# Masked-key term of attention: weights multiplied into the suffix values on GpSimd, then one identity matmul per query tile

A Trainium2 kernel in raw Bass, reviewed for correctness before it was run.

## The reference

~~~python
import numpy as np
import jax
import jax.numpy as jnp
def _softmax(x, axis=-1):
    return jax.nn.softmax(x, axis=axis)
def _gelu(x):
    return jax.nn.gelu(x, approximate=True)
def _silu(x):
    return jax.nn.silu(x)
def _sigmoid(x):
    return jax.nn.sigmoid(x)
def _layernorm(x, axis=-1, eps=1e-05):
    m = jnp.mean(x, axis=axis, keepdims=True)
    v = jnp.var(x, axis=axis, keepdims=True)
    return (x - m) / jnp.sqrt(v + eps)
def _scatter_add(tgt, idx, src, axis=0):
    return tgt.at[idx].add(src)
def _segment_sum(src, seg, n):
    return jax.ops.segment_sum(src, seg, n)
kernel_name = 'mk_prb_d1_jaxref_r4_a417ac'
def setup_inputs(seed: int=0):
    np.random.seed(seed)
    _w = jnp.asarray
    def _L0_attn_setup():
        import jax, jax.numpy as jnp
        import numpy as np
        D_MODEL = 256
        N_HEAD = 16
        HEAD_DIM = D_MODEL // N_HEAD
        key = jax.random.key(seed)
        k1, k2, k3 = jax.random.split(key, 3)
        x = jax.random.normal(k1, (2, 512, D_MODEL), dtype=jnp.float32)
        w_in = jax.random.normal(k2, (3 * D_MODEL, D_MODEL), dtype=jnp.float32) * (1.0 / np.sqrt(D_MODEL))
        w_out = jax.random.normal(k3, (D_MODEL, D_MODEL), dtype=jnp.float32) * (1.0 / np.sqrt(D_MODEL))
        return {'x': x, 'w_in': w_in, 'w_out': w_out}
    _L0_attn_in = _L0_attn_setup()
    def _L0_ffn_setup():
        import jax, jax.numpy as jnp
        import numpy as np
        DIM = 256
        def _reference_tuple_inner(x, W_r, W_k, W_v, mu_r, mu_k):
            B, T, C = x.shape
            x_prev = jnp.concatenate([jnp.zeros((B, 1, C), x.dtype), x[:, :-1, :]], axis=1)
            xr = mu_r * x + (1.0 - mu_r) * x_prev
            xk = mu_k * x + (1.0 - mu_k) * x_prev
            r = jax.nn.sigmoid(jnp.einsum('btc,dc->btd', xr, W_r))
            k = jnp.einsum('btc,dc->btd', xk, W_k)
            k_act = jnp.square(jax.nn.relu(k))
            out = r * jnp.einsum('btc,dc->btd', k_act, W_v)
            new_state = x[:, -1, :]
            return (out, new_state)
        key = jax.random.key(seed)
        ks = jax.random.split(key, 6)
        B, T, C = (8, 512, DIM)
        x = jax.random.normal(ks[0], (B, T, C), dtype=jnp.float32)
        s = 1.0 / np.sqrt(C)
        W_r = jax.random.uniform(ks[1], (C, C), jnp.float32, -s, s)
        W_k = jax.random.uniform(ks[2], (C, C), jnp.float32, -s, s)
        W_v = jax.random.uniform(ks[3], (C, C), jnp.float32, -s, s)
        mu_r = jax.random.uniform(ks[4], (C,), jnp.float32)
        mu_k = jax.random.uniform(ks[5], (C,), jnp.float32)
        return {'x': x, 'W_r': W_r, 'W_k': W_k, 'W_v': W_v, 'mu_r': mu_r, 'mu_k': mu_k}
    _L0_ffn_in = _L0_ffn_setup()
    _d = {'L0_attn_x': _L0_attn_in['x'], 'L0_attn_w_in': _L0_attn_in['w_in'], 'L0_attn_w_out': _L0_attn_in['w_out'], 'L0_ffn_W_r': _L0_ffn_in['W_r'], 'L0_ffn_W_k': _L0_ffn_in['W_k'], 'L0_ffn_W_v': _L0_ffn_in['W_v'], 'L0_ffn_mu_r': _L0_ffn_in['mu_r'], 'L0_ffn_mu_k': _L0_ffn_in['mu_k']}
    _x0 = _d['L0_attn_x']
    _d['L0_attn_x'] = jax.random.normal(jax.random.fold_in(jax.random.key(seed), 1), (2, 2048, 256), dtype=_x0.dtype)
    del _x0
    return _d
def reference(L0_attn_x, L0_attn_w_in, L0_attn_w_out, L0_ffn_W_r, L0_ffn_W_k, L0_ffn_W_v, L0_ffn_mu_r, L0_ffn_mu_k):
    def _L0_attn_ref(x, w_in, w_out):
        import jax, jax.numpy as jnp
        import numpy as np
        D_MODEL = 256
        N_HEAD = 16
        HEAD_DIM = D_MODEL // N_HEAD
        B, T, D = x.shape
        qkv = jnp.einsum('btd,ed->bte', x, w_in)
        q, k, v = jnp.split(qkv, 3, axis=2)
        def heads(t):
            return t.reshape(B, T, N_HEAD, HEAD_DIM).transpose(0, 2, 1, 3)
        q, k, v = (heads(q), heads(k), heads(v))
        att = jnp.einsum('bhqd,bhkd->bhqk', q, k) / np.sqrt(HEAD_DIM).astype(np.float32)
        causal = jnp.tril(jnp.ones((T, T), dtype=bool))
        att = jnp.where(causal, att, 0.0)
        att = jax.nn.softmax(att, axis=-1)
        out = jnp.einsum('bhqk,bhkd->bhqd', att, v)
        out = out.transpose(0, 2, 1, 3).reshape(B, T, D)
        return jnp.einsum('btd,ed->bte', out, w_out)
    def _L0_ffn_ref(x, W_r, W_k, W_v, mu_r, mu_k):
        import jax, jax.numpy as jnp
        import numpy as np
        DIM = 256
        def _reference_tuple_inner(x, W_r, W_k, W_v, mu_r, mu_k):
            B, T, C = x.shape
            x_prev = jnp.concatenate([jnp.zeros((B, 1, C), x.dtype), x[:, :-1, :]], axis=1)
            xr = mu_r * x + (1.0 - mu_r) * x_prev
            xk = mu_k * x + (1.0 - mu_k) * x_prev
            r = jax.nn.sigmoid(jnp.einsum('btc,dc->btd', xr, W_r))
            k = jnp.einsum('btc,dc->btd', xk, W_k)
            k_act = jnp.square(jax.nn.relu(k))
            out = r * jnp.einsum('btc,dc->btd', k_act, W_v)
            new_state = x[:, -1, :]
            return (out, new_state)
        return _reference_tuple_inner(x, W_r, W_k, W_v, mu_r, mu_k)[0]
    x = L0_attn_x
    xn = _layernorm(x, axis=-1)
    x = x + _L0_attn_ref(xn, L0_attn_w_in, L0_attn_w_out) + _L0_ffn_ref(xn, L0_ffn_W_r, L0_ffn_W_k, L0_ffn_W_v, L0_ffn_mu_r, L0_ffn_mu_k)
    return x
_drawn_inputs = setup_inputs
def setup_inputs(seed=0):
    import zlib
    import numpy as np
    out = dict(_drawn_inputs(seed))
    spreads = {}
    factors = {'L0_ffn_W_r': 3.308, 'L0_ffn_mu_r': 6.652}
    for name, (base, spread) in spreads.items():
        noise = np.random.default_rng([zlib.crc32(name.encode()), seed]).standard_normal(out[name].shape)
        drawn = base * np.exp(spread * noise) if base else spread * noise
        out[name] = jnp.asarray(drawn.astype(out[name].dtype))
    for name, factor in factors.items():
        out[name] = (out[name] * factor).astype(out[name].dtype)
    return out
~~~

## The kernel before

This version passed the check below.

Parts that the change does not touch are left out, as marked.

~~~python
from contextlib import ExitStack
import concourse.bass as bass
from concourse import mybir
F32 = mybir.dt.float32
BF16 = mybir.dt.bfloat16
F32R = mybir.dt.float32r
ALU = mybir.AluOpType
ACT = mybir.ActivationFunctionType
AX_X = mybir.AxisListType.X
P = 128
B, T, C = 2, 2048, 256
H, HD = 16, 16
SCALE = 0.25
EPS = 1e-5
CC = C // P
CH = 512
NCH = T // CH
SUB = CH // P
NT = T // P
GH = 4
NG = H // GH
HW = 32
NEG = -1e30
LOWEST = -3e38
Q_PARTS = (0, 1, 0)
K_PARTS = (0, 0, 1)
ROWS = HD * len(Q_PARTS)
SHIFT_PARTS = 2
KROWS = ROWS + SHIFT_PARTS
HALF = 64
HEAD_AT = (0, 2, 1, 3)
PIECE0 = [SUB * (GH // 2) * u * (u + 1) // 2 for u in range(NCH + 1)]
PIECES = PIECE0[NCH]
AHEAD_FROM = 17
HALVES = 2
TOKEN_STEPS = 12
PIECES_FROM = TOKEN_STEPS + 8
PIECES_UNTIL = B * NCH * TOKEN_STEPS - 2
WEIGHT_AT = {(3, 3): 0, (3, 10): 1, (1, 2): 2, (2, 8): 3}
SV_AT = {(3, 2): 0, (3, 4): 1, (3, 7): 2, (3, 9): 3}
FIRST_SV_AT = {(0, 0): 0, (0, 1): 1, (0, 2): 2, (0, 3): 3}
MAX_STEPS = 4
NORM_STEPS = 4
LAG = 2
NORM_AT = GH * LAG + 1
KT0 = [SUB * u * (u + 1) // 2 for u in range(NCH + 1)]
KTILES = KT0[NCH]
SLOTS = KTILES * GH
OUT_AT = {**{(2, 8 + k): k for k in range(4)}, **{(3, k): 4 + k for k in range(16)}}
OUTS = B * NT
DIAGS = 8
OUT_CHUNKS = len(OUT_AT) // SUB
ORING = 4
PRING = 16
SRING = 3
MRING = 2
MBANKS = 2 * MRING
def piece(f):
    u = max(v for v in range(NCH) if PIECE0[v] <= f)
    js, pc = divmod(f - PIECE0[u], u + 1)
    j, s = divmod(js, SUB)
    return u, j, s, pc, (CH if pc < u else P * (s + 1))
def key_tiles(u):
    return SUB * (u + 1)
def first_query(u, kt):
    return P * max(0, kt - SUB * u)
def spread_pieces():
    halves = [(u, kt, half) for u in range(NCH) for kt in range(key_tiles(u)) for half in range(HALVES)]
    return {halves[(AHEAD_FROM * HALVES + f) % PIECES]: [f] for f in range(PIECES)}
SPREAD = spread_pieces()
HEAD_START = sum(len(SPREAD[u, kt, half]) for u, kt, half in SPREAD if KT0[u] + kt >= AHEAD_FROM)
def pieces_at(u, kt, half):
    return SPREAD[u, kt, half], KT0[u] + kt >= AHEAD_FROM
def score_uses(first, last):
    uses = []
    for u in range(NCH):
        for kt in range(key_tiles(u)):
            uses += [("scores", (KT0[u] + kt) * GH + at) for at in range(GH // 2)]
            if first and (u, kt) in FIRST_SV_AT:
                uses.append(("own suffix", FIRST_SV_AT[u, kt]))
            if (u, kt) in SV_AT and not last:
                uses.append(("suffix", SV_AT[u, kt]))
            uses += [("scores", (KT0[u] + kt) * GH + at) for at in range(GH // 2, GH)]
    return uses
def bank_of(what, which, G):
    first, last = G == 0, G == B * NG - 1
    before = sum(len(score_uses(g == 0, False)) for g in range(G))
    return (before + score_uses(first, last).index((what, which))) % SRING
def rows_of(h, rows):
    return slice(h // 2 * HALF, h // 2 * HALF + rows)
def pieces_beside_tokens(n, step):
    def until(at):
        return HEAD_START * min(max(0, at - PIECES_FROM), PIECES_UNTIL - PIECES_FROM) // (PIECES_UNTIL - PIECES_FROM)
    return range(until(n * TOKEN_STEPS + step), until(n * TOKEN_STEPS + step + 1))
def build(nc, x, w_in_t, w_r_t, w_k_t, w_v_t, w_out_t, mu_rk, out):
    parts_d = nc.dram_tensor("parts_d", [2, 2 * B, C, T], F32, kind="Internal").ap()
    vpad_d = nc.dram_tensor("vpad_d", [B * NG, P, NT, GH * HW], F32, kind="Internal").ap()
    ffn_d = nc.dram_tensor("ffn_d", [B * T, C], F32, kind="Internal").ap()
    with ExitStack() as whole:
        ident = whole.enter_context(nc.sbuf_tensor("ident", [P, P], F32))
        w_out_sb = whole.enter_context(nc.sbuf_tensor("w_out_sb", [P, CC, C], F32))
        consts_ready = whole.enter_context(nc.semaphore("consts_ready"))
# ... lines 103 to 105 left out
        stage_tokens(nc, block, x, w_in_t, w_r_t, w_k_t, w_v_t, w_out_t, mu_rk,
                     parts_d, vpad_d, ffn_d, ident, w_out_sb, consts_ready, ops, stores)
        with ExitStack() as ctx:
            attn_t = ctx.enter_context(nc.sbuf_tensor("attn_t", [P, B * CC, T], F32))
            stage_attention(nc, block, ops, stores, ident, attn_t, ffn_d, w_out_sb, out)
class Stores:
    CREDIT = 16
    PARTS = 2 * 2 * 16
    FREE = 2
    def __init__(self, nc, ctx):
        def sem(name):
            return ctx.enter_context(nc.semaphore(name))
# ... lines 118 to 130 left out
class Operands:
    def __init__(self, nc, ctx, parts_d, vpad_d):
        def sb(name, shape, dt=F32):
            return ctx.enter_context(nc.sbuf_tensor(name, shape, dt))
        def sem(name):
            return ctx.enter_context(nc.semaphore(name))
# ... lines 137 to 163 left out
        self.shift_d = nc.dram_tensor("shift_d", [2, SHIFT_PARTS, 2, GH // 2, CH], F32, kind="Internal").ap()
# ... lines 165 to 193 left out
    def place_ones(self, sp):
        sp.wait_ge(self.consts_set, 5)
        for e in range(2):
            rows = self.k_op[e * HALF + ROWS:e * HALF + KROWS].rearrange("r p j (n w) -> r (p j n) w", w=P).bitcast(F32)
            sp.dma_start(rows, self.ones[0:SHIFT_PARTS].unsqueeze(1).broadcast_to([SHIFT_PARTS, GH * NT, P])).then_inc(self.ones_placed, 16)
    def load_scores(self, sp, i, p, half):
        cols = slice(half * (T // 2), (half + 1) * (T // 2))
# ... lines 201 to 219 left out
    def place_shift(self, sp, p, u, n):
# ... lines 221 to 223 left out
        for b in range(P // HW):
            sp.dma_start(by_block[b], self.shift_t[b * HW:(b + 1) * HW, u % 2]).then_inc(self.shift_stored, 16)
        sp.wait_ge(self.shift_stored, (n + 1) * (P // HW) * 16)
        for part in range(SHIFT_PARTS):
            for e in range(2):
                row = e * HALF + ROWS + part
                sp.dma_start(self.q_op[row:row + 1, p, :, u * CH:(u + 1) * CH].bitcast(F32),
                             self.shift_d[u % 2, part, e].unsqueeze(0)).then_inc(self.shift_loaded[u % 2], 16)
    def load_values(self, sp, i, p):
        sp.dma_start(self.v_sb[:, p], self.v_in[i, p]).then_inc(self.v_loaded[p], 16)
# ... lines 234 to 261 left out
    def max_step(self, dve, k, u, n, reduced):
# ... lines 263 to 267 left out
        if k == 1:
            dve.wait_ge(self.max_ready, n + 1)
            dve.tensor_scalar(by_head[0].bitcast(F32R), self.row_max[:, u], -1.0, None, ALU.mult).then_inc(self.hi_ready, 1)
        if k == 2:
            dve.wait_ge(self.hi_ready, n + 1)
            dve.scalar_tensor_tensor(by_head[1], self.row_max[:, u], -1.0, by_head[0], ALU.mult,
                                     ALU.subtract).then_inc(self.shift_ready, 1)
        if k == 3:
            dve.wait_ge(self.shift_ready, n + 1)
            if n >= 2:
                dve.wait_ge(self.shift_stored, (n - 1) * (P // HW) * 16)
            dve.transpose(self.shift_t[:, u % 2], self.shift[:, u].rearrange("p s r h -> p (s r h)")).then_inc(self.shift_t_ready, 1)
    def after_piece(self, dve, f, n0, base, close):
# ... lines 281 to 287 left out
def stage_tokens(nc, block, x, w_in_t, w_r_t, w_k_t, w_v_t, w_out_t, mu_rk,
                 parts_d, vpad_d, ffn_d, ident, w_out_sb, consts_ready, ops, stores):
    with ExitStack() as ctx:
        def sb(name, shape, dt=F32):
            return ctx.enter_context(nc.sbuf_tensor(name, shape, dt))
        def ps(name, shape):
            return ctx.enter_context(nc.psum_tensor(name, shape, F32))
        def sem(name):
            return ctx.enter_context(nc.semaphore(name))
# ... lines 297 to 339 left out
        CREDIT, PARTS_STORED, FREE = stores.CREDIT, stores.PARTS, stores.FREE
# ... lines 341 to 397 left out
        def _(pool):
            def batch(b, last):
                for c in range(NCH):
# ... lines 401 to 404 left out
                    pool.wait_ge(relu_ready, n + 1)
                    pool.tensor_tensor(k_act[:], k_act[:], k_act[:], ALU.mult).then_inc(k_act_ready, 1)
                    for half in range(2):
                        tiles = slice(half * 2, half * 2 + 2)
                        pool.wait_ge(gated_ready, FREE + n * 2 + half + 1)
                        pool.tensor_tensor(ffn[:, par, tiles], ffn[:, par, tiles], x_in[:, par, tiles],
                                           ALU.add).then_inc(ffn_ready, 1)
            pool.memset(ident[:], 0.0).then_inc(setup_done, 1)
            pool.memset(zeros[:], 0.0).then_inc(setup_done, 1)
            pool.wait_ge(setup_done, 2)
            pool.affine_select(out=ident[:], in_=ident[:], compare_op=ALU.not_equal, fill=1.0, base=0,
                               pattern=[[-1, P]], channel_multiplier=1).then_inc(consts_ready, 1)
            pool.memset(v_pad[:, :, :, :, HD:HW], 1.0).then_inc(setup_done, 1)
            ops.set_constants(pool)
            for b in range(B):
# ... lines 420 to 430 left out
        def normalise_tokens(dve, n, par):
            dve.wait_ge(root_ready, n + 1)
            dve.reciprocal(inv_root[:], root[:]).then_inc(newton, 1)
            dve.wait_ge(newton, n * 4 + 1)
            dve.tensor_tensor(fix[:], inv_root[:], inv_root[:], ALU.mult).then_inc(newton, 1)
            dve.wait_ge(newton, n * 4 + 2)
            dve.tensor_tensor(fix[:], fix[:], var_eps[:], ALU.mult).then_inc(newton, 1)
            dve.wait_ge(newton, n * 4 + 3)
            dve.tensor_scalar(fix[:], fix[:], -0.5, 1.5, ALU.mult, ALU.add).then_inc(newton, 1)
            dve.wait_ge(newton, n * 4 + 4)
            dve.tensor_tensor(rstd[:], inv_root[:], fix[:], ALU.mult).then_inc(rstd_ready, 1)
            dve.wait_ge(rstd_ready, n + 1)
            for s in range(SUB):
                dve.tensor_scalar(xn[:, s], x_in[:, par, s], mean_var[:, s, 0:1], rstd[:, s:s + 1],
                                  ALU.subtract, ALU.mult).then_inc(xn_ready, 1)
        @block.vector
        def _(dve):
            def prev_terms(z):
                for cc in range(CC):
                    dve.tensor_scalar(mixed[:, z, cc], xn_t[:, cc, 0:CH], one_less_mu[:, z, cc:cc + 1],
                                      None, ALU.mult).then_inc(prev_ready, 1)
            def mix_tokens(n, z):
                for cc in range(CC):
                    dve.wait_ge(prev_ready, n * 4 + 2 * (1 - z) + cc + 1)
                    dve.scalar_tensor_tensor(mixed[:, z, cc], xn_t[:, cc, 1:CH + 1], mu[:, z, cc:cc + 1],
                                             mixed[:, z, cc], ALU.mult, ALU.add).then_inc(mixed_ready, 1)
            def low_part(n, par, j):
                dve.wait_ge(hi_ready, n * 4 + j + 1)
                dve.scalar_tensor_tensor(parts[:, par, 1, j], ps_qk[:, j % 2], SCALE if j < CC else 1.0,
                                         parts[:, par, 0, j], ALU.mult, ALU.subtract).then_inc(parts_ready, 1)
            def gate_half(n, par, half):
                dve.wait_ge(o_ready, n * 2 + half + 1)
                dve.wait_ge(gate_ready, FREE + n * 2 + half + 1)
                dve.tensor_tensor(ffn[:, par, half * 2:half * 2 + 2], ffn[:, par, half * 2:half * 2 + 2],
                                  ps_qk[:, half].rearrange("p (s c) -> p s c", c=C), ALU.mult).then_inc(gated_ready, 1)
            def batch(b, last):
                def pieces(c, step):
# ... lines 468 to 502 left out
            dve.wait_ge(mu_loaded, 16)
            dve.tensor_scalar(one_less_mu[:], mu[:], -1.0, 1.0, ALU.mult, ALU.add).then_inc(mu_ready, 1)
            dve.wait_ge(mu_ready, 1)
            for b in range(B):
# ... lines 507 to 554 left out
        def _(pe):
# ... lines 556 to 579 left out
            def batch(b, last_batch):
                def pieces(c, step):
                    at = (b * NCH + c, step)
                    some = pieces_beside_tokens(*at)
                    for f in some:
                        if f == 0:
                            pe.wait_ge(ops.consts_made, 10)
# ... lines 587 to 589 left out
                for c in range(NCH):
# ... lines 591 to 612 left out
                    for half in range(2):
                        pe.wait_ge(v_pad_ready, n * 2 + half + 1)
                        two_tiles(ps_vr[:, half], half, mixed[:, 0], w_r_sb).then_inc(r_ready, 1)
                        pieces(c, 8 + half)
                    if not (last_batch and c == NCH - 1):
                        turn_tokens(n + 1)
                    pe.wait_ge(k_act_ready, n + 1)
                    for half in range(2):
                        pe.wait_ge(parts_ready, n * 4 + 3 + half)
                        two_tiles(ps_qk[:, half].rearrange("p (s c) -> p s c", c=C), half, k_act,
                                  w_v_sb).then_inc(o_ready, 1)
                        pieces(c, 10 + half)
            pe.wait_ge(consts_ready, 1)
            turn_tokens(0)
            pe.wait_ge(w_in_loaded, 16)
            for b in range(B):
                batch(b, b == B - 1)
def stage_attention(nc, block, ops, stores, ident, attn_t, ffn_d, w_out_sb, out):
    with ExitStack() as ctx:
        def sb(name, shape, dt=F32):
            return ctx.enter_context(nc.sbuf_tensor(name, shape, dt))
        def ps(name, shape):
            return ctx.enter_context(nc.psum_tensor(name, shape, F32))
        def sem(name):
            return ctx.enter_context(nc.semaphore(name))
        probs = sb("probs", [P, PRING, CH])
        masked_weight = sb("masked_weight", [P, NCH, GH * SUB])
        diag_weight = sb("diag_weight", [P, 2, GH * SUB, P])
        sums = sb("sums", [P, 2, CH])
        turned = sb("turned", [P, CH])
        inv_denom = sb("inv_denom", [P, CH // HW])
        normed = sb("normed", [P, 2, CH])
        ps_s = ps("ps_s", [P, SRING, CH])
        ps_m = ps("ps_m", [P, MBANKS, CH])
        ps_o = ps("ps_o", [P, CH])
        weight_ready, diag_ready = sem("weight_ready"), sem("diag_ready")
        suffix_ready, v_after_ready = sem("suffix_ready"), sem("v_after_ready")
        scores_ready, probs_ready, probs_masked, probs_used = (
            sem("scores_ready"), sem("probs_ready"), sem("probs_masked"), sem("probs_used"))
        masked_done, sums_ready, turned_ready, denom_ready, divided, normed_ready = (
            sem("masked_done"), sem("sums_ready"), sem("turned_ready"), sem("denom_ready"),
            sem("divided"), sem("normed_ready"))
        normed_stored = [sem("normed_stored0"), sem("normed_stored1")]
        ffn_loaded = [sem(f"ffn_loaded{k}") for k in range(ORING)]
        out_stored = [sem(f"out_stored{k}") for k in range(ORING)]
        y_ready, total_ready = sem("y_ready"), sem("total_ready")
        ffn_tiles = ffn_d.rearrange("(n s p) c -> n p s c", s=SUB, p=P)
        out_tiles = out.rearrange("(n s p) c -> n p s c", s=SUB, p=P)
        passed = sem("passed_mask")
        STORES = GH * 16
        USED = PRING // GH
        q_op, k_op, v_sb, after, v_after = ops.q_op, ops.k_op, ops.v_sb, ops.after, ops.v_after
        keys_after, ones, row_max, shift_loaded, SHIFTS = ops.keys_after, ops.ones, ops.row_max, ops.shift_loaded, ops.SHIFTS
        front_loaded, back_loaded, after_ready, max_ready, shift_ready = (
            ops.front_loaded, ops.back_loaded, ops.after_ready, ops.max_ready, ops.shift_ready)
        total = [buf[:, 0, half * 8:half * 8 + 8].rearrange("p (s a) f -> p s (a f)", s=SUB)
                 for buf in (v_sb, v_after) for half in range(ORING // 2)]
        def unit_of(i, p, u):
            return (i * 2 + p) * NCH + u
        def weighed_to(n):
            return n // NCH * KTILES + KT0[n % NCH] + USED
        @block.sync
        def _(sp):
            def keep_normed(i, p, u):
                sp.wait_ge(normed_ready, unit_of(i, p, u) + 3)
                for h in range(GH):
                    row = (p * GH + h) * HD
                    sp.dma_start(attn_t[row:row + HD, i, u * CH:(u + 1) * CH],
                                 normed[h * HW:h * HW + HD, u % 2]).then_inc(normed_stored[u % 2], 16)
            def store_chunk(n):
                sp.wait_ge(total_ready, SUB * (n + 1))
                sp.dma_start(out_tiles[n], total[n % ORING]).then_inc(out_stored[n % ORING], 16)
            def group(i, p, first=False, last=False):
                if not last:
                    if not first:
                        sp.wait_ge(scores_ready, (i * 2 + p) * SLOTS)
                    ops.load_scores(sp, i + p, 1 - p, 0)
                if not first:
                    keep_normed(i - 1 + p, 1 - p, NCH - 1)
                ops.place_shift(sp, p, 2, unit_of(i, p, 2))
                if not last:
                    sp.wait_ge(masked_done, unit_of(i, p, 0) + 1)
                    sp.wait_ge(probs_used, weighed_to(unit_of(i, p, 0)))
                    ops.load_values(sp, i + p, 1 - p)
                    ops.load_scores(sp, i + p, 1 - p, 1)
                keep_normed(i, p, 0)
                keep_normed(i, p, 1)
                ops.place_shift(sp, p, 3, unit_of(i, p, 3))
                if last:
                    store_chunk(0)
                keep_normed(i, p, 2)
                if not last:
                    ops.place_shift(sp, 1 - p, 0, unit_of(i, p, NCH))
                    ops.place_shift(sp, 1 - p, 1, unit_of(i, p, NCH + 1))
                if last:
                    for n in range(1, OUT_CHUNKS):
                        store_chunk(n)
                    keep_normed(i, p, NCH - 1)
                    for n in range(OUT_CHUNKS, B * NCH):
                        store_chunk(n)
            stores.parts_and_values(sp)
            sp.sem_inc(probs_ready, SRING)
            sp.sem_inc(probs_used, USED)
            sp.sem_inc(masked_done, 1)
            sp.sem_inc(sums_ready, 1)
            sp.sem_inc(normed_ready, 2)
            for half in range(2):
                sp.sem_inc(normed_stored[half], STORES)
            group(0, 0, first=True)
            for i in range(B * CC - 1):
                group(i, 1)
                group(i + 1, 0)
            group(B * CC - 1, 1, last=True)
            for s in normed_stored:
                sp.wait_ge(s, STORES * (1 + B * NG * NCH // 2))
            for s in out_stored:
                sp.wait_ge(s, 16 * (B * NCH // ORING))
        @block.gpsimd
        def _(pool):
            def spread_weight(u, n):
                pool.wait_ge(weight_ready, n + 1)
                if not isinstance(n, int) or n > 0:
                    pool.wait_ge(masked_done, n)
                for d in range(DIAGS):
                    some = slice(d * GH * SUB // DIAGS, (d + 1) * GH * SUB // DIAGS)
                    pool.tensor_tensor(diag_weight[:, u % 2, some], ident[:].unsqueeze(1).broadcast_to([P, GH * SUB // DIAGS, P]),
                                       masked_weight[:, u, some].unsqueeze(2).broadcast_to([P, GH * SUB // DIAGS, P]),
                                       ALU.mult).then_inc(diag_ready, 1)
            def load_chunk(n):
                if n >= ORING:
                    pool.wait_ge(out_stored[n % ORING], 16 * (n // ORING))
                pool.dma_start(total[n % ORING], ffn_tiles[n]).then_inc(ffn_loaded[n % ORING], 16)
            def group(i, p, first=False, last=False):
                G = i * 2 + p
                for u in range(NCH):
                    if u == 2 and not last:
                        pool.wait_ge(v_after_ready, G * 4 + 4)
                        ops.add_up_after(pool, 1 - p, G + 1, i + 1 + p)
                    if last and u == 1:
                        pool.wait_ge(masked_done, unit_of(i, p, 0) + 1)
                        pool.wait_ge(probs_used, weighed_to(unit_of(i, p, 0)))
                        for n in range(ORING):
                            load_chunk(n)
                    if last and u == NCH - 1:
                        for n in range(ORING, B * NCH - 1):
                            load_chunk(n)
                    if u == NCH - 1 and not last:
                        spread_weight(0, unit_of(i, p, NCH))
                    for kt in range(SUB * u, SUB * u + SUB):
                        for h in range(GH):
                            slot = (KT0[u] + kt) * GH + h
                            pool.wait_ge(probs_ready, G * SLOTS + slot + 1 + SRING)
                            pool.sem_inc(passed, 1)
                            blk = probs[:, slot % PRING, 0:P]
                            pool.affine_select(out=blk, in_=blk, compare_op=ALU.is_ge, fill=0.0, base=0,
                                               pattern=[[1, P]], channel_multiplier=-1).then_inc(probs_masked, 1)
                    if last and u == NCH - 1:
                        load_chunk(B * NCH - 1)
                    if u < NCH - 1:
                        spread_weight(u + 1, unit_of(i, p, u + 1))
            stores.parts_and_values(pool)
            spread_weight(0, 0)
            stores.ffn(pool)
            group(0, 0, first=True)
            for i in range(B * CC - 1):
                group(i, 1)
                group(i + 1, 0)
            group(B * CC - 1, 1, last=True)
        @block.scalar
        def _(act):
            def weight(n, u):
                act.wait_ge(max_ready, n + 1)
                act.activation(masked_weight[:, u], row_max[:, u].rearrange("p h s -> p (h s)"), ACT.Exp,
                               scale=-1.0).then_inc(weight_ready, 1)
            def keep_suffix(p, quad, n, bank):
                act.wait_ge(suffix_ready, n + 1)
                act.copy(v_after[:, p, quad * SUB:(quad + 1) * SUB].rearrange("p s (h w) -> p (s h) w", w=HW)[:, :, 0:HD],
                         ps_s[:, bank, 0:SUB * GH * HD].rearrange("p (f d) -> p f d", d=HD)).then_inc(v_after_ready, 1)
            def keep_sums(n, par):
                act.wait_ge(masked_done, n + 2)
                act.wait_ge(probs_used, weighed_to(n + 1))
                act.wait_ge(normed_ready, n + 1)
                act.copy(sums[:, par], ps_o[:]).then_inc(sums_ready, 1)
            def group(i, p, first=False, last=False):
                G = i * 2 + p
                for u in range(NCH):
                    nxt = NCH if u == NCH - 1 else 0
                    for kt in range(key_tiles(u)):
                        width = CH - first_query(u, kt)
                        act.wait_ge(probs_used, G * KTILES + KT0[u] + kt + 1)
                        for h in range(GH):
# ... lines 804 to 809 left out
                            if first and (u, kt) in FIRST_SV_AT:
                                keep_suffix(0, FIRST_SV_AT[u, kt], FIRST_SV_AT[u, kt],
                                            bank_of("own suffix", FIRST_SV_AT[u, kt], i * 2 + p))
                            if (u, kt) in SV_AT and not last:
                                keep_suffix(1 - p, SV_AT[u, kt], (G + 1) * 4 + SV_AT[u, kt],
                                            bank_of("suffix", SV_AT[u, kt], i * 2 + p))
                            if (u, kt) in WEIGHT_AT and not (nxt and last):
                                weight(unit_of(i, p, WEIGHT_AT[u, kt] + nxt), WEIGHT_AT[u, kt])
                        if kt == LAG - 1 and not (first and u == 0):
                            keep_sums(unit_of(i, p, u - 1), (u - 1) % 2)
                if last:
                    keep_sums(unit_of(i, p, NCH - 1), 1)
            stores.parts_and_values(act)
            for u in range(2):
                weight(u, u)
            group(0, 0, first=True)
            for i in range(B * CC - 1):
# ... lines 827 to 830 left out
        def _(dve):
            def norm_step(k, n, par, stored):
                blocks = turned[:].rearrange("p (b w) -> p b w", w=HW)
                if k == 0:
                    if n == 0:
# ... lines 836 to 842 left out
                if k == 2:
                    dve.wait_ge(denom_ready, n + 1)
                    dve.tensor_tensor(blocks[:, :, 0:HD], blocks[:, :, 0:HD],
                                      inv_denom[:].unsqueeze(2).broadcast_to([P, CH // HW, HD]), ALU.mult).then_inc(divided, 1)
                if k == 3:
                    dve.wait_ge(divided, n + 1)
# ... lines 849 to 856 left out
            def group(i, p, first=False, last=False):
                G = i * 2 + p
                for u in range(NCH):
                    for hs in range(key_tiles(u) * GH):
# ... lines 861 to 866 left out
                        for back, since in ((1, hs), (2, hs + key_tiles(u - 1) * GH)):
                            k, between = divmod(since - NORM_AT, GH)
                            if 0 <= k < NORM_STEPS and not between and u - back >= -1 and not (first and u < back):
                                norm_step(k, unit_of(i, p, u - back), (u - back) % 2, unit_of(i, p, u - back) // 2)
                        if last and hs % GH == GH - 1 and (u, hs // GH) in OUT_AT:
                            add_tile(OUT_AT[u, hs // GH])
                if last:
                    for k in range(NORM_STEPS):
                        norm_step(k, unit_of(i, p, NCH - 1), 1, G * (NCH // 2) + (NCH - 1) // 2)
                    for k in range(len(OUT_AT), OUTS):
                        add_tile(k)
# ... lines 878 to 883 left out
        def _(pe):
            def wait_for_bank(what, which, i, p, first, last):
                uses = score_uses(first, last)
                G = i * 2 + p
                at = uses.index((what, which)) - SRING
                if at < 0:
                    if not first:
                        pe.wait_ge(probs_ready, G * SLOTS + at + 1 + SRING)
                elif uses[at][0] == "scores":
                    pe.wait_ge(probs_ready, G * SLOTS + uses[at][1] + 1 + SRING)
                elif uses[at][0] == "own suffix":
                    pe.wait_ge(v_after_ready, uses[at][1] + 1)
                else:
                    pe.wait_ge(v_after_ready, (G + 1) * 4 + uses[at][1] + 1)
            def sum_suffix(p, quad, n, bank):
                pe.wait_ge(after_ready, (n + 1) * (NT - 1))
                tiles = slice(quad * SUB, (quad + 1) * SUB)
                values = v_sb[:, p, tiles].rearrange("p s (h w) -> p (s h) w", w=HW)[:, :, 0:HD]
                width = SUB * GH * HD
                pe.matmul(ps_s[:, bank, 0:width], keys_after[:], values, start=True, stop=False)
                pe.matmul(ps_s[:, bank, 0:width], ones[:], after[:, tiles].rearrange("p s h d -> p (s h d)"),
                          start=False, stop=True).then_inc(suffix_ready, 1)
            def score_tile(u, kt, at, i, p, first, last):
                slot = (KT0[u] + kt) * GH + at
                h = HEAD_AT[at]
                rows = rows_of(h, KROWS)
                q0 = first_query(u, kt)
                wait_for_bank("scores", slot, i, p, first, last)
                pe.matmul(ps_s[:, bank_of("scores", slot, i * 2 + p), 0:CH - q0], k_op[rows, p, h % 2, kt * P:(kt + 1) * P],
                          q_op[rows, p, h % 2, u * CH + q0:(u + 1) * CH], start=True, stop=True).then_inc(scores_ready, 1)
            def weigh_values(p, u, kt, G):
                n = G * NCH + u
                if kt == 0:
                    pe.wait_ge(sums_ready, n + 1)
                if kt < SUB * u:
                    pe.wait_ge(probs_ready, G * SLOTS + (KT0[u] + kt + 1) * GH + SRING)
                else:
                    pe.wait_ge(probs_masked, n * (SUB * GH) + (kt - SUB * u + 1) * GH)
                q0 = first_query(u, kt)
                for at, h in enumerate(HEAD_AT):
                    last = pe.matmul(ps_o[h * HW:(h + 1) * HW, q0:CH], v_sb[:, p, kt, h * HW:(h + 1) * HW],
                                     probs[:, ((KT0[u] + kt) * GH + at) % PRING, 0:CH - q0],
                                     start=(kt == 0), stop=(kt == key_tiles(u) - 1))
                last.then_inc(probs_used, 1)
            def masked_keys(p, u, G):
                pe.wait_ge(diag_ready, (G * NCH + u + 1) * DIAGS)
                pe.wait_ge(v_after_ready, G * 4 + 4)
                for s in range(SUB):
                    for h in range(GH):
                        last = pe.matmul(ps_o[h * HW:(h + 1) * HW, s * P:(s + 1) * P],
                                         v_after[:, p, u * SUB + s, h * HW:(h + 1) * HW],
                                         diag_weight[:, u % 2, h * SUB + s], start=False, stop=False)
                last.then_inc(masked_done, 1)
            def finish_unit(p, u, G, step):
                weigh_values(p, u, key_tiles(u) - LAG + step, G)
            def output_tile(k):
                n, t = divmod(k, SUB)
                b, c = divmod(n, NCH)
                if k < MBANKS:
                    pe.wait_ge(ops.piece_reduced, B * NG * PIECES + MRING)
                else:
                    pe.wait_ge(total_ready, k + 1 - MBANKS)
                pe.wait_ge(normed_stored[c % 2], ((b + 1) * NG * (NCH // 2) - (NCH // 2 - 1 - c // 2) + 1) * STORES)
                for cc in range(CC):
                    last = pe.matmul(ps_m[:, k % MBANKS, 0:C], attn_t[:, b * CC + cc, c * CH + t * P:c * CH + (t + 1) * P],
                                     w_out_sb[:, cc], start=(cc == 0), stop=(cc == CC - 1))
                last.then_inc(y_ready, 1)
            def between_scores(i, p, u, kt, first, last):
                G = i * 2 + p
                nxt = NCH if u == NCH - 1 else 0
                if kt == LAG - 1 and u > 0:
                    masked_keys(p, u - 1, G)
                elif kt == LAG - 1 and not first:
                    masked_keys(1 - p, NCH - 1, G - 1)
                if last and (u, kt) in OUT_AT:
                    output_tile(OUT_AT[u, kt])
                if first and (u, kt) in FIRST_SV_AT:
                    wait_for_bank("own suffix", FIRST_SV_AT[u, kt], i, p, first, last)
                    sum_suffix(0, FIRST_SV_AT[u, kt], 0, bank_of("own suffix", FIRST_SV_AT[u, kt], i * 2 + p))
                if (u, kt) in SV_AT and not last:
                    wait_for_bank("suffix", SV_AT[u, kt], i, p, first, last)
                    sum_suffix(1 - p, SV_AT[u, kt], G + 1, bank_of("suffix", SV_AT[u, kt], i * 2 + p))
            def group(i, p, first=False, last=False):
                G = i * 2 + p
                if not first:
                    pe.wait_ge(front_loaded[p], ops.loaded(p, i + 1))
                    pe.wait_ge(back_loaded[p], ops.loaded(p, i + 1))
                for u in range(NCH):
                    nxt = NCH if u == NCH - 1 else 0
                    pe.wait_ge(shift_loaded[u % 2], (G * (NCH // 2) + u // 2 + 2) * SHIFTS)
                    for kt in range(key_tiles(u)):
                        for at in range(GH):
                            score_tile(u, kt, at, i, p, first, last)
                            some, ahead = pieces_at(u, kt, at // 2)
                            if at % 2 == 0 and not (ahead and last):
                                for f in some:
                                    if ahead and f == 0:
                                        pe.wait_ge(front_loaded[1 - p], ops.loaded(1 - p, i + 1 + p))
# ... lines 982 to 986 left out
                            if at == GH - 1:
                                if kt >= LAG:
                                    weigh_values(p, u, kt - LAG, G)
                                elif u > 0:
                                    finish_unit(p, u - 1, G, kt)
                                elif not first:
                                    finish_unit(1 - p, NCH - 1, G - 1, kt)
                if last:
# ... lines 995 to 1009 left out
def kernel(L0_attn_x, L0_attn_w_in, L0_attn_w_out, L0_ffn_W_r, L0_ffn_W_k, L0_ffn_W_v, L0_ffn_mu_r, L0_ffn_mu_k):
    import numpy as np
    import concourse.bacc as bacc
    from concourse.bass_utils import run_bass_kernel_spmd
    def laid(a, turn=False):
        a = np.asarray(a)
        return np.ascontiguousarray(a.T if turn else a)
# ... lines 1017 to 1027 left out
    args = [nc.dram_tensor(name, a.shape, F32, kind="ExternalInput").ap() for name, a in inputs.items()]
    y = nc.dram_tensor("y", (B * T, C), F32, kind="ExternalOutput").ap()
# ... lines 1030 to 1033 left out
~~~

## The change

The masked keys contribute exp(-row max) times the suffix sum of the values, added into `ps_o`. Earlier, GpSimd built sixteen weighted diagonal matrices per unit and the TensorEngine ran sixteen small matmuls against them. Now GpSimd multiplies the suffix values by the per-query, per-head weight in a single `tensor_tensor` into `v_masked`, and four full-width matmuls against `ident` transpose and add the result. This shrinks the buffer from 16 KiB to 4 KiB per partition and cuts work on both engines.

~~~diff
--- before.py
+++ after.py
@@ -47,9 +47,8 @@
 KTILES = KT0[NCH]
 SLOTS = KTILES * GH
 OUT_AT = {**{(2, 8 + k): k for k in range(4)}, **{(3, k): 4 + k for k in range(16)}}
 OUTS = B * NT
-DIAGS = 8
 OUT_CHUNKS = len(OUT_AT) // SUB
 ORING = 4
 PRING = 16
 SRING = 3
@@ -636,9 +635,9 @@
         def sem(name):
             return ctx.enter_context(nc.semaphore(name))
         probs = sb("probs", [P, PRING, CH])
         masked_weight = sb("masked_weight", [P, NCH, GH * SUB])
-        diag_weight = sb("diag_weight", [P, 2, GH * SUB, P])
+        v_masked = sb("v_masked", [P, 2, SUB, GH * HW])
         sums = sb("sums", [P, 2, CH])
         turned = sb("turned", [P, CH])
         inv_denom = sb("inv_denom", [P, CH // HW])
         normed = sb("normed", [P, 2, CH])
@@ -728,17 +727,17 @@
             for s in out_stored:
                 sp.wait_ge(s, 16 * (B * NCH // ORING))
         @block.gpsimd
         def _(pool):
-            def spread_weight(u, n):
+            def weigh_after(p, u, n):
                 pool.wait_ge(weight_ready, n + 1)
-                if not isinstance(n, int) or n > 0:
+                pool.wait_ge(v_after_ready, (n // NCH + 1) * 4)
+                if n > 0:
                     pool.wait_ge(masked_done, n)
-                for d in range(DIAGS):
-                    some = slice(d * GH * SUB // DIAGS, (d + 1) * GH * SUB // DIAGS)
-                    pool.tensor_tensor(diag_weight[:, u % 2, some], ident[:].unsqueeze(1).broadcast_to([P, GH * SUB // DIAGS, P]),
-                                       masked_weight[:, u, some].unsqueeze(2).broadcast_to([P, GH * SUB // DIAGS, P]),
-                                       ALU.mult).then_inc(diag_ready, 1)
+                by_head = v_after[:, p, u * SUB:(u + 1) * SUB].rearrange("p s (h w) -> p s h w", w=HW)
+                weight = masked_weight[:, u].rearrange("p (h s) -> p s h", s=SUB).unsqueeze(3).broadcast_to([P, SUB, GH, HW])
+                pool.tensor_tensor(v_masked[:, u % 2].rearrange("p s (h w) -> p s h w", w=HW), by_head, weight,
+                                   ALU.mult).then_inc(diag_ready, 1)
             def load_chunk(n):
                 if n >= ORING:
                     pool.wait_ge(out_stored[n % ORING], 16 * (n // ORING))
                 pool.dma_start(total[n % ORING], ffn_tiles[n]).then_inc(ffn_loaded[n % ORING], 16)
@@ -756,9 +755,9 @@
                     if last and u == NCH - 1:
                         for n in range(ORING, B * NCH - 1):
                             load_chunk(n)
                     if u == NCH - 1 and not last:
-                        spread_weight(0, unit_of(i, p, NCH))
+                        weigh_after(1 - p, 0, unit_of(i, p, NCH))
                     for kt in range(SUB * u, SUB * u + SUB):
                         for h in range(GH):
                             slot = (KT0[u] + kt) * GH + h
                             pool.wait_ge(probs_ready, G * SLOTS + slot + 1 + SRING)
@@ -768,12 +767,12 @@
                                                pattern=[[1, P]], channel_multiplier=-1).then_inc(probs_masked, 1)
                     if last and u == NCH - 1:
                         load_chunk(B * NCH - 1)
                     if u < NCH - 1:
-                        spread_weight(u + 1, unit_of(i, p, u + 1))
+                        weigh_after(p, u + 1, unit_of(i, p, u + 1))
             stores.parts_and_values(pool)
-            spread_weight(0, 0)
             stores.ffn(pool)
+            weigh_after(0, 0, 0)
             group(0, 0, first=True)
             for i in range(B * CC - 1):
                 group(i, 1)
                 group(i + 1, 0)
@@ -925,15 +924,11 @@
                                      probs[:, ((KT0[u] + kt) * GH + at) % PRING, 0:CH - q0],
                                      start=(kt == 0), stop=(kt == key_tiles(u) - 1))
                 last.then_inc(probs_used, 1)
             def masked_keys(p, u, G):
-                pe.wait_ge(diag_ready, (G * NCH + u + 1) * DIAGS)
-                pe.wait_ge(v_after_ready, G * 4 + 4)
+                pe.wait_ge(diag_ready, G * NCH + u + 1)
                 for s in range(SUB):
-                    for h in range(GH):
-                        last = pe.matmul(ps_o[h * HW:(h + 1) * HW, s * P:(s + 1) * P],
-                                         v_after[:, p, u * SUB + s, h * HW:(h + 1) * HW],
-                                         diag_weight[:, u % 2, h * SUB + s], start=False, stop=False)
+                    last = pe.matmul(ps_o[:, s * P:(s + 1) * P], v_masked[:, u % 2, s], ident[:], start=False, stop=False)
                 last.then_inc(masked_done, 1)
             def finish_unit(p, u, G, step):
                 weigh_values(p, u, key_tiles(u) - LAG + step, G)
             def output_tile(k):
~~~

## The check

The check is the build for the chip, then a run in the instruction-level simulator with its race detector on. The run must end, and the outputs must be finite and agree with the reference within bounds. The ways it can end:

A. it passes
B. a data race: two accesses to the same memory (SBUF, PSUM or DRAM) that nothing orders, a PSUM bank conflict among them
C. a semaphore race: a wait that different increments can meet, or an increment or clear that is not ordered with a wait and can change what the wait sees
D. deadlock or hang: instructions wait on each other for ever, whether the build finds the cycle, the simulator stops, or the run times out
E. NaN or inf turns up in an output or on the way
F. wrong values: finite, but they differ from the reference by more than the check allows
G. a read of memory that was never written or still holds another tile's data, or an access out of bounds
H. the build refuses the kernel: no space, an operand or instruction that the hardware rules do not allow, or a check of the builder such as low-precision accumulation
I. the chip stops the program with an error

## The review, before the run

**Arithmetic and layout: safe.** The old term was `v_after[q, c] * w[q]` placed at `ps_o[c, q]`. The new one is `v_masked.T @ ident`, which is the same product. `masked_weight` is filled as `"p h s -> p (h s)"`, and the new read `"p (h s) -> p s h"` matches it. Heads stay in natural order, as in the old `h * SUB + s`.

**Operands: probably safe.** The weight view has three free dims with steps 1, 4, 0, which a three-dimension pattern should hold. GpSimd touches only SBUF here. The matmul is 128×128 fp32 into 128 columns of one bank.

**PSUM accumulation: safe.** `start=False` lands on columns that `weigh_values` with `kt == 0` opened in all four quadrants.

**`v_masked` reuse: safe.** `pool.wait_ge(masked_done, n)` with the one initial increment means unit n-2, the last user of that half, is finished.

**`v_after` overwrite: safe.** ScalarE rewrites a half only after `suffix_ready`. The PE issues that suffix after a `masked_keys` that waited for the pool's read through `diag_ready`.

**`diag_ready` count: safe.** There is one increment per unit and the wait is `G * NCH + u + 1`.

**Steady state of the new `v_after_ready` wait: safe.** In group G at u = 3 the pool waits for (G+2)·4, met after the suffix at (3, 9). The masks queued behind it are for kt 12 to 15, and the PE first needs them at kt = 14.

**First group: not safe.** The pool now runs `weigh_after(0, 0, 0)` before `group(0, 0, first=True)`. With n = 0 its new wait is `pool.wait_ge(v_after_ready, (n // NCH + 1) * 4)`, so `v_after_ready` must reach 4. The pool can issue none of the first group's `affine_select` masks until then.

The four increments come from `keep_suffix` at `FIRST_SV_AT`: (0,0), (0,1), (0,2) and (0,3). Each needs `sum_suffix` on the PE in that kt. `score_uses` places it between the second and third score tile of that kt.

Trace of the PE in unit 0:
- kt = 0 and kt = 1: scores, suffix 0 and suffix 1. No values are weighed, because LAG is 2 and this is the first group.
- kt = 2: scores and suffix 2. Then, at `at == GH - 1`, it calls `weigh_values(p, u, kt - LAG, G)` for key tile 0.
- Since u = 0, key tile 0 is diagonal, so that call waits `probs_masked >= n * (SUB * GH) + (kt - SUB * u + 1) * GH`, which is 4.
- kt = 3: suffix 3, never reached.

`probs_masked` is incremented only by the pool's masks. The startup `sem_inc` list covers `probs_ready`, `probs_used`, `masked_done`, `sums_ready`, `normed_ready` and `normed_stored`, and gives `probs_masked` no credit.

So the pool holds with `v_after_ready` at 3, wanting 4. The PE holds with `probs_masked` at 0, wanting 4. Each queue is in order, and the work that would release the other lies behind its own wait.

ScalarE cannot break the cycle. Its four tiles of `probs_used` credit carry it through kt = 2, but kt = 3 needs scores the PE never issues.

The earlier version escaped because `spread_weight(0, 0)` waited only on `weight_ready`. ScalarE supplied that before its first group, and the PE alone waited for `v_after_ready` to reach 4, at u = 1. Moving the call behind `stores.ffn` does not help, since it still precedes the first masks. Placing it after unit 0's masks would work: its consumer, `masked_keys(p, 0, 0)`, runs only at u = 1, kt = 1.

**Races before the stall: none found.** The new read of `v_after` sits behind its wait, and `masked_weight[:, 0]` is guarded by `weight_ready`.

The place that deserves least trust is the call of `weigh_after(0, 0, 0)` ahead of the first group.

Chances: A 3%, B 1%, C 1%, D 91%, E 0.5%, F 1%, G 0.5%, H 1.5%, I 0.5%.

Forecast: D.

## The result

The version deadlocked.

~~~text
DeadlockException: Deadlock detected!
simulate(): machine quiescent with 42 timeline(s) still parked — deadlock:
  core 0 I-1949: parked on SemWait { wait: SyncWait { sync_type: semaphore, id: 176, ant_name: Some("normed_ready"), wait_mode: sem_ge_imm, wait_value: Some(3), wait_reg: None }, receive_overhead_ns: 0 }
  core 0 I-2627: parked on SemWait { wait: SyncWait { sync_type: semaphore, id: 166, ant_name: Some("v_after_ready"), wait_mode: sem_ge_imm, wait_value: Some(4), wait_reg: None }, receive_overhead_ns: 35 }
  core 0 I-2629: parked on DeviceAcquire { device: Engine { engine: Pool, component: WAIT_STAGE }, role: OTHER, parts: DeviceParts { mask: 65535, mode: 0 } }
  core 0 I-4564: parked on SemWait { wait: SyncWait { sync_type: semaphore, id: 167, ant_name: Some("scores_ready"), wait_mode: sem_ge_imm, wait_value: Some(13), wait_reg: None }, receive_overhead_ns: 8 }
  core 0 I-4566: parked on DeviceAcquire { device: Engine { engine: Activation, component: WAIT_STAGE }, role: OTHER, parts: DeviceParts { mask: 65535, mode: 0 } }
  core 0 I-4568: parked on DeviceAcquire { device: Engine { engine: Activation, component: WAIT_STAGE }, role: OTHER, parts: DeviceParts { mask: 65535, mode: 0 } }
  core 0 I-4570: parked on DeviceAcquire { device: Engine { engine: Activation, component: WAIT_STAGE }, role: OTHER, parts: DeviceParts { mask: 65535, mode: 0 } }
  core 0 I-4572: parked on DeviceAcquire { device: Engine { engine: Activation, component: WAIT_STAGE }, role: OTHER, parts: DeviceParts { mask: 65535, mode: 0 } }
  core 0 I-4574: parked on DeviceAcquire { device: Engine { engine: Activation, component: WAIT_STAGE }, role: OTHER, parts: DeviceParts { mask: 65535, mode: 0 } }
  core 0 I-7685: parked on SemWait { wait: SyncWait { sync_type: semaphore, id: 109, ant_name: Some("piece_ready"), wait_mode: sem_ge_imm, wait_value: Some(53), wait_reg: None }, receive_overhead_ns: 7 }
  core 0 I-7687: parked on DeviceAcquire { device: Engine { engine: DVE, component: WAIT_STAGE }, role: OTHER, parts: DeviceParts { mask: 65535, mode: 0 } }
  core 0 I-7689: parked on DeviceAcquire { device: Engine { engine: DVE, component: WAIT_STAGE }, role: OTHER, parts: DeviceParts { mask: 65535, mode: 0 } }
  core 0 I-7691: parked on DeviceAcquire { device: Engine { engine: DVE, component: WAIT_STAGE }, role: OTHER, parts: DeviceParts { mask: 65535, mode: 0 } }
  core 0 I-7693: parked on DeviceAcquire { device: Engine { engine: DVE, component: WAIT_STAGE }, role: OTHER, parts: DeviceParts { mask: 65535, mode: 0 } }
[cut]
~~~

## The repair

A later version passed the same check. Against the failing version:

~~~diff
--- before.py
+++ after.py
@@ -761,23 +761,24 @@
                         for h in range(GH):
                             slot = (KT0[u] + kt) * GH + h
                             pool.wait_ge(probs_ready, G * SLOTS + slot + 1 + SRING)
                             pool.sem_inc(passed, 1)
                             blk = probs[:, slot % PRING, 0:P]
                             pool.affine_select(out=blk, in_=blk, compare_op=ALU.is_ge, fill=0.0, base=0,
                                                pattern=[[1, P]], channel_multiplier=-1).then_inc(probs_masked, 1)
                     if last and u == NCH - 1:
                         load_chunk(B * NCH - 1)
+                    if first and u == 0:
+                        weigh_after(p, 0, 0)
                     if u < NCH - 1:
                         weigh_after(p, u + 1, unit_of(i, p, u + 1))
             stores.parts_and_values(pool)
             stores.ffn(pool)
-            weigh_after(0, 0, 0)
             group(0, 0, first=True)
             for i in range(B * CC - 1):
                 group(i, 1)
                 group(i + 1, 0)
             group(B * CC - 1, 1, last=True)
         @block.scalar
         def _(act):
             def weight(n, u):
                 act.wait_ge(max_ready, n + 1)
~~~

## Which parts matter

Each of these was run through the same check:

- only the part of the repair at lines 770 to 770 (from `if u < NCH - 1:`) of the failing version: deadlocked, as before
- only the part of the repair at lines 774 to 774 (from `weigh_after(0, 0, 0)`) of the failing version: read memory that it had not written, or went out of bounds ("RuntimeError: Attempt to read data for sbuf tensor v_masked (id: 46) accessed memory that's potentially conflicting with /   - parts (line 291, ")

## Why

**Fault.** `weigh_after` gained `pool.wait_ge(v_after_ready, (n // NCH + 1) * 4)`. The call `weigh_after(0, 0, 0)` stands in front of `group(0, 0, first=True)`. With n = 0 it waits for `v_after_ready` to reach 4. Every `affine_select` of the first group comes later in the GpSimd program, so no mask can be issued until then.

**Code order on each engine.**

- GpSimd: the wait for `v_after_ready` ≥ 4 comes first. The masks of unit 0, each of which increments `probs_masked`, come after it.
- TensorE, unit 0: suffix 0 belongs to kt 0, suffix 1 to kt 1 and suffix 2 to kt 2. At the end of kt 2, `weigh_values(p, u, kt - LAG, G)` runs for key tile 0. In unit 0 that tile is diagonal, so it waits for `probs_masked` ≥ (0 + 1) · GH = 4. Suffix 3 belongs to kt 3, after that wait.
- ScalarE: `keep_suffix` increments `v_after_ready` once per suffix, in the order of `FIRST_SV_AT`.

GpSimd therefore waits for the fourth suffix, which TensorE holds behind its wait for masks. TensorE waits for masks, which GpSimd holds behind its wait for the suffix. The `sp.sem_inc` list gives `probs_masked` no credit.

**The message.**

- GpSimd is parked on `v_after_ready` with `wait_value: Some(4)`.
- ScalarE is parked on `scores_ready` with value 13. Three key tiles of four heads make 12, so 13 is the first score tile of kt 3. ScalarE is thus past kt 2 and has kept three suffixes.
- The sync engine is parked on `normed_ready` with value 3, which is `keep_normed(0, 0, 0)`: 0 + 3 against a credit of 2. This follows from the stall.
- The vector engine waits on `piece_ready` at 53, which also fits a stopped TensorE.

The printed list is cut before any TensorE entry. Its wait on `probs_masked` is read from the code.

The version before did not close this cycle. `spread_weight(0, 0)` waited only for `weight_ready`, which ScalarE supplies with `weight(u, u)` before its first group. The wait that the change moved stood in `masked_keys`, first reached at u = 1, kt = 1. GpSimd's own printed wait for `v_after_ready` came at u = 2, behind the masks of units 0 and 1.

**The repair.** It moves the call behind the masks of unit 0, under `if first and u == 0:`. The four masks of kt 0 then free TensorE to reach suffix 3, and the wait is met. The first consumer, `masked_keys(p, 0, 0)`, still finds its data in time.

Both edits are needed, as the partial runs show:

- Adding the call inside the group and keeping the early one deadlocked as before. The early call alone holds GpSimd.
- Removing the early call without adding the new one did not end in the deadlock. It ended in a refused read of `v_masked`, on bytes tied to `parts`. The code explains this: `weigh_after(p, 1, 1)` then makes the first `diag_ready` increment but fills half 1. `masked_keys` for unit 0 waits for `diag_ready` ≥ 1, passes, and reads half 0, which no call of `weigh_after` has filled.

So removing the early call lifts the stall, and the new call restores the write and the count. The order itself is cured and no check is silenced. The new layout, the four identity matmuls and the one-per-unit `diag_ready` count are untouched by the repair and passed with it.

**Not settled.** Whether `weigh_after(0, 0, 0)` in the old place, before `stores.ffn(pool)`, would stall the same way was not run. By the code it would, since it would still precede the masks. The full text of the refused read is cut.

## On a chip

The fault would hang a chip too: two in-order instruction streams wait on semaphores whose missing increments depend on the other's later work (through ScalarE in the case of `v_after_ready`), so the execute would time out. This rests on the kernel's code and on the Trainium skill: "TensorE: Matmul & The Clock Gate" says matmuls stay in program order and GpSimd's queue is FIFO, and "Debugging Trainium Hangs" lists unsatisfiable semaphore waits as a usual cause. No chip run is shown.

## The review in hindsight

The review was right on cause and letter. The deciding step was to list what GpSimd has queued behind the new wait, and then walk TensorE through unit 0 trip by trip. That walk gave `probs_masked` ≥ 4 at the end of kt 2 against a fourth suffix in kt 3. It also checked the startup credits and found none for `probs_masked`. The predicted holding value of 3 for `v_after_ready` agrees with ScalarE stopping at `scores_ready` 13.

It proposed placing the call after unit 0's masks, which is what the passing version does.

Two details are loose. The review says that in the earlier version the PE alone waited for `v_after_ready`, but GpSimd also waited for it at u = 2, behind the masks of units 0 and 1. The other is "Its four tiles of `probs_used` credit carry it through kt = 2". ScalarE waits for `G * KTILES + KT0[u] + kt + 1`, which is 4 at kt 3, so the credit of 4 covers kt 3 as well. Missing scores stopped it there, as the message shows, and the conclusion is unaffected.

## What to carry to other kernels

When a wait moves from one engine to another, list everything queued behind it on the new engine and ask whether the increments it waits for depend on any of that work. Check the first trip separately: here the first group's fourth suffix comes after TensorE's first need for a mask, and the later placements of the same call passed unchanged. When a blocking call is moved, check that each consumer still has its own call, because a later call's increment can satisfy a count while the buffer the reader wants is still unwritten.
